# A change to a kernel

A Trainium2 kernel in Tile for eight cores. Each change is traced through the code before it is run; then its result is given, and at the end why.

## The inputs

From the reference program:

~~~python
kernel_name = 'mk_seq_postln_d1_jaxref_r8_73e5c8'
~~~

The reference program's inputs, by name, type and shape, before any split over the cores:

~~~text
L0_attn_x: bfloat16 [2, 1024, 256]
L0_attn_w_dkv: bfloat16 [256, 64]
L0_attn_w_kr: bfloat16 [256, 64]
L0_attn_w_uk: bfloat16 [64, 2048]
L0_attn_w_uv: bfloat16 [64, 2048]
L0_attn_w_dq: bfloat16 [256, 192]
L0_attn_w_qr: bfloat16 [192, 1024]
L0_attn_w_uq: bfloat16 [192, 2048]
L0_attn_w_o: bfloat16 [2048, 256]
L0_ffn_w1: bfloat16 [682, 256]
L0_ffn_w3: bfloat16 [682, 256]
L0_ffn_w2: bfloat16 [256, 682]
~~~

## The kernel

This version passes the check below.

~~~python
import numpy as np
import ml_dtypes
from contextlib import ExitStack
import concourse.bass as bass
import concourse.tile as tile
from concourse import mybir
BF = mybir.dt.bfloat16
HF = mybir.dt.float16
F32 = mybir.dt.float32
ACT = mybir.ActivationFunctionType
ALU = mybir.AluOpType
AX = mybir.AxisListType
S = 1024
D = 256
TOK = 256
HID = 682
HS = 86
SHIFT = 70.0
SCALE = float(1.0 / np.sqrt(np.float32(192.0)))
EPS = 1e-5
R_LO = float(np.exp(-80.0))
R_HI = float(np.exp(70.0))
BIAS = -SHIFT
ALL8 = ("core_a", "core_b", "hbm")
def input_shard_spec():
    return {
        "L0_attn_x": ("core_a", None, None),
        "L0_attn_w_uq": (None, ALL8),
        "L0_attn_w_uk": (None, ALL8),
        "L0_attn_w_uv": (None, ALL8),
        "L0_attn_w_o": (ALL8, None),
        "L0_ffn_w2": (ALL8, None),
    }
def _tables():
    inv = 1.0 / 10000.0 ** (np.arange(0, 64, 2, dtype=np.float32) / 64.0)
    ang = np.arange(S, dtype=np.float32)[:, None] * inv[None, :].astype(np.float32)
    cc = np.repeat(np.cos(ang).T, 2, axis=0)
    ss = np.repeat(np.sin(ang).T, 2, axis=0)
    ss[0::2] *= -1.0
    full = np.stack([np.concatenate([cc, cc]), np.concatenate([ss, ss])], axis=1)
    keys = np.concatenate([full[0:64, 0], full[0:64, 1]], axis=0)
    return np.ascontiguousarray(full).astype(np.float16), np.ascontiguousarray(keys).astype(np.float16)
def kernel(tc: tile.TileContext, ins: dict, outs: list) -> None:
    nc = tc.nc
    x = ins["L0_attn_x"]
    g = lambda n: ins["L0_attn_" + n]
    f = lambda n: ins["L0_ffn_" + n]
    out = outs[0]
    groups = [list(range(8))]
    full_np, keys_np = _tables()
    table = nc.inline_tensor(full_np, name="rope_tab")
    ktable = nc.inline_tensor(keys_np, name="rope_keys")
    eye_h = nc.inline_tensor(np.eye(128, dtype=np.float16), name="eye_h")
    eye_b = nc.inline_tensor(np.eye(128, dtype=ml_dtypes.bfloat16), name="eye_b")
    mk = np.ones((8, 128), np.float32)
    mk[7, 0:6] = 0.0
    mask_t = nc.inline_tensor(mk, name="mask_t")
    with ExitStack() as es:
        cp = es.enter_context(tc.sbuf_pool(name="const", bufs=1))
        wp = es.enter_context(tc.sbuf_pool(name="work", bufs=2))
        qp = es.enter_context(tc.sbuf_pool(name="qp", bufs=4))
        ppool = es.enter_context(tc.sbuf_pool(name="pt", bufs=5))
        psS = es.enter_context(tc.psum_pool(name="psS", bufs=2))
        psB = es.enter_context(tc.psum_pool(name="psB", bufs=1))
        xb = [cp.tile([128, 4, 256], BF, name=f"xb{i}") for i in range(2)]
        eyeb = cp.tile([128, 128], BF, name="eyeb")
        eyeh = cp.tile([128, 128], HF, name="eyeh")
        wuqs = cp.tile([96, 2, 256], BF, name="wuqs")
        wuks = cp.tile([64, 256], BF, name="wuks")
        wk = cp.tile([128, 2, 128], BF, name="wk")
        wdq = cp.tile([128, 2, 192], BF, name="wdq")
        kt = cp.tile([128, S], HF, name="kt")
        qt = cp.tile([128, 2, TOK], HF, name="qt")
        cols = ((0, 256), (256, 640), (640, 1024))
        wqr = [cp.tile([96, 2, hi - lo], BF, name=f"wqr{lo}") for lo, hi in cols]
        wqrs = [cp.tile([96, 2, hi - lo], BF, name=f"wqrs{lo}") for lo, hi in cols]
        wuvs = cp.tile([64, 256], BF, name="wuvs")
        wos = cp.tile([128, 2, 256], BF, name="wos")
        w13 = cp.tile([HS, 2, 256], BF, name="w13")
        w2s = cp.tile([32, 688], BF, name="w2s")
        xo = cp.tile([128, 2, 256], BF, name="xo")
        mask = cp.tile([128, 1], F32, name="mask")
        nc.sync.dma_start(out=xb[0][:], in_=x[0, 0:512].rearrange("(t p) d -> p t d", p=128))
        nc.scalar.dma_start(out=eyeb[:], in_=eye_b[:, :])
        nc.sync.dma_start(out=xb[1][:], in_=x[0, 512:1024].rearrange("(t p) d -> p t d", p=128))
        nc.scalar.dma_start(out=wuqs[:], in_=g("w_uq").rearrange("(r p) n -> p r n", p=96))
        nc.scalar.dma_start(out=wuks[:], in_=g("w_uk")[:, :])
        nc.sync.dma_start(out=wk[:, :, 0:64], in_=g("w_kr").rearrange("(c p) n -> p c n", p=128))
        nc.scalar.dma_start(out=wdq[:], in_=g("w_dq").rearrange("(c p) n -> p c n", p=128))
        nc.sync.dma_start(out=wk[:, :, 64:128], in_=g("w_dkv").rearrange("(c p) n -> p c n", p=128))
        nc.sync.dma_start(out=wqr[0][:], in_=g("w_qr")[:, 0:256].rearrange("(r p) n -> p r n", p=96))
        nc.sync.dma_start(out=kt[:, 0:512], in_=ktable[:, 0:512])
        nc.sync.dma_start(out=kt[:, 512:1024], in_=ktable[:, 512:1024])
        pid = nc.sync.partition_id()
        off = (pid % 4) * TOK
        nc.sync.dma_start(out=qt[:], in_=table[:, :, bass.ds(off, TOK)])
        hoff = nc.s_assert_within(pid * HS - (pid // 7) * 6, 0, HID - HS,
                                  skip_runtime_bounds_check_because="pid <= 7, and pid // 7 takes the last slice back to HID - HS")
        nc.sync.dma_start(out=wqr[1][:], in_=g("w_qr")[:, 256:640].rearrange("(r p) n -> p r n", p=96))
        nc.gpsimd.memset(w2s[:, 602:608], 0.0)
        for i, n in enumerate(("w1", "w3")):
            nc.sync.dma_start(out=w13[:, i, :], in_=f(n)[bass.ds(hoff, HS), :])
        nc.sync.dma_start(out=wqr[2][:], in_=g("w_qr")[:, 640:1024].rearrange("(r p) n -> p r n", p=96))
        nc.sync.dma_start(out=w2s[:, 0:602], in_=f("w2")[:, 0:602])
        nc.sync.dma_start(out=w2s[:, 608:688], in_=f("w2")[:, 602:682])
        nc.sync.dma_start(out=mask[:], in_=mask_t[bass.ds(pid, 1), :].rearrange("a p -> p a"))
        nc.sync.dma_start(out=wuvs[:], in_=g("w_uv")[:, :])
        nc.sync.dma_start(out=wos[:], in_=g("w_o").rearrange("(h p) n -> p h n", p=128))
        nc.sync.dma_start(out=eyeh[:], in_=eye_h[:, :])
        nc.sync.dma_start(out=xo[:], in_=x[0, bass.ds(off, TOK), :].rearrange("(t p) d -> p t d", p=128))
        mhalf = cp.tile([128, 1], F32, name="mhalf")
        nc.gpsimd.memset(mhalf[:], -0.5)
        ones = cp.tile([128, 128], F32, name="ones")
        nc.gpsimd.memset(ones[:], 1.0)
        z = cp.tile([128, 512], BF, name="z")
        nc.vector.memset(z[:], 0.0)
        warm = cp.tile([128, 1], F32, name="warm")
        nc.scalar.activation(warm[:], mhalf[:], ACT.Exp)
        es.enter_context(tc.manual_schedule(engines={mybir.EngineType.PE, mybir.EngineType.Activation, mybir.EngineType.DVE, mybir.EngineType.Pool}))
        def s_tile(dt=F32):
            return psS.tile([128, 2, 512], dt, name="ps_s")
        def bank(tag, shape, dt=F32):
            return psB.tile(shape, dt, name="ps_" + tag)
        def keep_warm(n, tag):
            zp = bank(tag, [128, 512])
            for _ in range(n):
                nc.tensor.matmul(zp[:], z[:, 0:128], z[:], start=True, stop=True)
        keep_warm(8, "C")
        pid_pe = nc.tensor.partition_id()
        off_pe = (pid_pe % 4) * TOK
        def swap(dst, src, eng):
            d = dst.rearrange("p (i two) -> p i two", two=2)
            v = src.rearrange("p (i two) -> p i two", two=2)
            for b in range(2):
                eng.tensor_copy(d[:, :, b], v[:, :, 1 - b])
        wks = cp.tile([128, 2, 128], BF, name="wks")
        for c in range(2):
            nc.gpsimd.tensor_copy(wks[:, c, 0:64], wk[:, c, 0:64])
            swap(wks[:, c, 64:128], wk[:, c, 0:64], nc.gpsimd)
        def swap_qr(i):
            for r in range(2):
                swap(wqrs[i][:, r], wqr[i][:, r], nc.gpsimd)
        swap_qr(0)
        wqk_all = cp.tile([96, 8, 256], HF, name="wqk_all")
        wvo_all = cp.tile([128, 8, 256], HF, name="wvo_all")
        wqk_own = cp.tile([96, 256], HF, name="wqk_own")
        tT = cp.tile([128, 512], BF, name="tT")
        xT = cp.tile([128, 2, S], BF, name="xT")
        def x_t(n):
            for c in range(2):
                p = s_tile(BF)[:, 0, :] if n == 0 else bank("AO"[c], [128, 512], BF)[:]
                for t in range(4):
                    nc.tensor.transpose(p[:, t * 128:(t + 1) * 128], xb[n][:, t, c * 128:(c + 1) * 128], eyeb[:])
                (nc.scalar.copy if c else nc.vector.tensor_copy)(xT[:, c, n * 512:(n + 1) * 512], p)
        x_t(0)
        p = bank("L", [128, 512], BF)
        for h in range(2):
            for r in range(2):
                nc.tensor.transpose(p[:, h * 192 + r * 96:h * 192 + r * 96 + 96], wuqs[:, r, h * 128:(h + 1) * 128], eyeb[0:96, 0:96])
        for h in range(2):
            nc.tensor.transpose(p[:, 384 + h * 64:448 + h * 64], wuks[:, h * 128:(h + 1) * 128], eyeb[0:64, 0:64])
        nc.vector.tensor_copy(tT[:], p[:])
        x_t(1)
        p = bank("L", [96, 2, 128])
        for h in range(2):
            for r in range(2):
                nc.tensor.matmul(p[:, r, h * 64:h * 64 + 64], tT[:, h * 192 + r * 96:h * 192 + r * 96 + 96],
                                 tT[:, 384 + h * 64:448 + h * 64], start=True, stop=True)
        nc.vector.tensor_copy(wqk_own[:], p[:].rearrange("p r n -> p (r n)"))
        with tc.collective(replica_groups=groups, shared_outs=[wqk_all[:]], sems=1) as cc:
            inc = cc.remote_dma_broadcast_einops(wqk_all[:], wqk_own[:], remote_sem=cc.sems[0], repeat="R p f -> S p R f")
            cc.wait_inc(cc.sems[0], inc, acquire=[wqk_all[:]])
        swap_qr(1)
        swap_qr(2)
        kn = cp.tile([128, S], HF, name="kn")
        pk = [s_tile()[:, 0, :] for _ in range(2)]
        for n in range(2):
            for c in range(2):
                nc.tensor.matmul(pk[n], wks[:, c, :], xT[:, c, n * 512:(n + 1) * 512], start=c == 0, stop=c == 1)
        ta = wp.tile([128, S], HF, name="kta")
        def rope_k(n):
            c = slice(n * 512, (n + 1) * 512)
            nc.vector.tensor_tensor(out=ta[:, c], in0=pk[n], in1=kt[:, c], op=ALU.mult)
            nc.vector.tensor_tensor(out=kn[0:64, c], in0=ta[0:64, c], in1=ta[64:128, c], op=ALU.add)
        rope_k(0)
        rope_k(1)
        cq = cp.tile([96, 2, TOK], HF, name="cq")
        pc = bank("A", [96, 2, 256])
        for m in range(2):
            for c in range(2):
                nc.tensor.matmul(pc[:, m, :], wdq[:, c, m * 96:m * 96 + 96], xT[:, c, bass.ds(off_pe, TOK)], start=c == 0, stop=c == 1)
        nc.scalar.copy(cq[:], pc[:])
        pl = [bank(t, [128, 512])[:] for t in "OC"]
        for n in range(2):
            for c in range(2):
                nc.tensor.matmul(pl[n], wk[:, c, :], xT[:, c, n * 512:(n + 1) * 512], start=c == 0, stop=c == 1)
            nc.scalar.copy(kn[64:128, n * 512:(n + 1) * 512], pl[n][64:128])
        v1 = cp.tile([128, 8, 65], HF, name="v1")
        nc.gpsimd.memset(v1[:, :, 64:65], 1.0)
        def values():
            pv = bank("C", [128, 8, 64])
            for t in range(8):
                for c in range(2):
                    nc.tensor.matmul(pv[:, t, :], xT[:, c, t * 128:(t + 1) * 128], wk[:, c, 64:128], start=c == 0, stop=c == 1)
            nc.scalar.copy(v1[:, :, 0:64], pv[:])
        qh = [cp.tile([128, 2, 2, 128], HF, name=f"qh{j}") for j in range(8)]
        def rope_q(j, tag="A"):
            part_j = 0 if j < 2 else 1 if j < 5 else 2
            lo = j * 128 - cols[part_j][0]
            ab = bank(tag, [128, 2, 256])
            for k, w in enumerate((wqr[part_j], wqrs[part_j])):
                for r in range(2):
                    nc.tensor.matmul(ab[:, k, :], w[:, r, lo:lo + 128], cq[:, r, :], start=r == 0, stop=r == 1)
            if j == 3:
                src = qp.tile([128, 2, 256], HF, name="qab")
                nc.scalar.copy(src[:], ab[:])
            else:
                src = ab
            tq = qp.tile([128, 2, 256], HF, name="qta")
            nc.vector.tensor_tensor(out=tq[:], in0=src[:], in1=qt[:], op=ALU.mult)
            for i in range(2):
                t = tq[i * 64:i * 64 + 64].rearrange("p k (b q) -> p k b q", b=2)
                (nc.vector if j < 2 else nc.gpsimd).tensor_tensor(out=qh[j][0:64, :, i, :], in0=t[:, 0], in1=t[:, 1], op=ALU.add)
        partners = {}
        def rope_mm(j, copy):
            part_j = 1 if j < 5 else 2
            lo = j * 128 - cols[part_j][0]
            a = bank("A", [128, 256])
            for r in range(2):
                nc.tensor.matmul(a[:], wqr[part_j][:, r, lo:lo + 128], cq[:, r, :], start=r == 0, stop=r == 1)
            ab = qp.tile([128, 2, 256], HF, name="qab")
            copy(ab[:, 0], a[:])
            for i in range(2):
                nc.sync.dma_start(out=ab[i::2, 1], in_=ab[1 - i::2, 0])
            partners[j] = ab
        def rope_fin(j):
            tq = qp.tile([128, 2, 256], HF, name="qta")
            nc.vector.tensor_tensor(out=tq[:], in0=partners[j][:], in1=qt[:], op=ALU.mult)
            for i in range(2):
                t = tq[i * 64:i * 64 + 64].rearrange("p k (b q) -> p k b q", b=2)
                nc.gpsimd.tensor_tensor(out=qh[j][0:64, :, i, :], in0=t[:, 0], in1=t[:, 1], op=ALU.add)
        def lat_q(j, tag="L"):
            pq = bank(tag, [128, 2, 128])
            for r in range(2):
                nc.tensor.matmul(pq[:], wqk_all[:, j, r * 128:(r + 1) * 128], cq[:, r, :], start=r == 0, stop=r == 1)
            copy = nc.scalar.copy if j < 1 else nc.vector.tensor_copy
            for i in range(2):
                copy(qh[j][64:128, :, i, :], pq[i * 64:i * 64 + 64])
        olat = [cp.tile([128, 8, 2, 64], HF, name=f"olat{b}") for b in range(2)]
        rsum = cp.tile([128, 2, 8, 2], F32, name="rsum")
        pts, pos, accs, oTs = {}, {}, {}, {}
        def chunk(i):
            return i // 16, (i // 2) % 8, i % 2
        def scores(i):
            b, j, kh = chunk(i)
            ps = psS.tile([128, 4, 256], F32, name="ps_s")
            for kb in range(4):
                kk = (kh * 4 + kb) * 128
                nc.tensor.matmul(ps[:, kb, :], kn[:, kk:kk + 128], qh[j][:, b].rearrange("p i q -> p (i q)"), start=True, stop=True)
            pt = ppool.tile([128, 4, 2, 128], BF, name="ptile")
            nc.scalar.activation(pt[:].rearrange("p k i q -> p k (i q)"), ps[:], ACT.Exp, bias=BIAS, scale=SCALE)
            pts[i] = pt
        def pv(i):
            b, j, kh = chunk(i)
            if kh == 0:
                pos[0] = bank("A" if i == 30 else "O", [128, 2, 65])
            po = pos[0]
            pt = pts.pop(i)
            for u in range(2):
                for kb in range(4):
                    nc.tensor.matmul(po[:, u, :], pt[:, kb, u, :], v1[:, kh * 4 + kb, :], start=kh == 0 and kb == 0 and u == 0, stop=kh == 1 and kb == 3 and u == 1)
            if kh == 1:
                normalize(po, b, j)
        def normalize(po, b, j):
            l = rsum[:, b, j, :]
            nc.vector.reciprocal(l, po[:, :, 64])
            nc.vector.tensor_tensor(out=olat[b][:, j], in0=po[:, :, 0:64], in1=l.unsqueeze(2).to_broadcast([128, 2, 64]), op=ALU.mult)
        def o_t(b, js, tag):
            p = bank(tag, [128, len(js), 128], HF)
            for u, j in enumerate(js):
                nc.tensor.transpose(p[:, u, :], olat[b][:, j].rearrange("p h l -> p (h l)"), eyeh[:])
            oT = wp.tile([128, len(js), 128], HF, name=f"oT{len(js)}")
            nc.vector.tensor_copy(oT[:], p[:])
            for u, j in enumerate(js):
                oTs[b, j] = oT[:, u, :]
        def proj(b, js):
            if js[0] == 0:
                accs[b] = bank("C", [128, 256])
                nc.tensor.matmul(accs[b][:], eyeb[:], xo[:, b, :], start=True, stop=False)
            for j in js:
                nc.tensor.matmul(accs[b][:], oTs.pop((b, j)), wvo_all[:, j, :], start=False, stop=j == 7)
        sc = cp.tile([128, 8], F32, name="sc")
        neg = cp.tile([128, 3], F32, name="neg")
        part = cp.tile([128, 3], F32, name="part")
        part_all = cp.tile([128, 8, 3], F32, name="part_all")
        up_own = cp.tile([128, 344], BF, name="up_own")
        up_all = cp.tile([128, 8, 344], BF, name="up_all")
        dn_own = cp.tile([128, 192], BF, name="dn_own")
        dn_all = cp.tile([128, 8, 192], BF, name="dn_all")
        nc.gpsimd.memset(dn_own[:, 160:192], 0.0)
        w13T = cp.tile([128, 4, 768], BF, name="w13T")
        nc.gpsimd.memset(w13T[:, :, 688:768], 0.0)
        wuvT = cp.tile([128, 128], BF, name="wuvT")
        wvo_own = cp.tile([128, 256], HF, name="wvo_own")
        q13 = cp.tile([HS, 2, 256], BF, name="q13")
        q2 = cp.tile([32, 688], BF, name="q2")
        def gather(dst, src):
            with tc.collective(replica_groups=groups, shared_outs=[dst[:]], sems=1) as cc:
                inc = cc.remote_dma_broadcast_einops(dst[:], src[:], remote_sem=cc.sems[0], repeat="R p f -> S p R f")
                cc.wait_inc(cc.sems[0], inc, acquire=[dst[:]])
        nc.gpsimd.memset(part[:], 0.0)
        def abs_sum(i):
            src, n = ((w13[:, 0, :], HS), (w13[:, 1, :], HS), (w2s[:], 32))[i]
            with nc.allow_low_precision(reason="fp32 sums"):
                nc.vector.tensor_reduce(part[0:n, i:i + 1], src, axis=AX.X, op=ALU.add, apply_absolute_value=True)
            if i == 2:
                nc.gpsimd.tensor_scalar(out=part[:, 0:2], in0=part[:, 0:2], scalar1=mask[:, 0:1], scalar2=None, op0=ALU.mult)
                gather(part_all, part)
        def wvo_a():
            p = bank("C", [128, 128], BF)
            for h in range(2):
                nc.tensor.transpose(p[:, h * 64:h * 64 + 64], wuvs[:, h * 128:(h + 1) * 128], eyeb[0:64, 0:64])
            nc.vector.tensor_copy(wuvT[:], p[:])
        def wvo_b():
            p = bank("C", [128, 256])
            for h in range(2):
                nc.tensor.matmul(p[h * 64:h * 64 + 64, :], wuvT[:, h * 64:h * 64 + 64], wos[:, h, :], start=True, stop=True)
            nc.vector.tensor_copy(wvo_own[:], p[:])
            gather(wvo_all, wvo_own)
        tot = cp.tile([128, 3], F32, name="tot")
        def totals():
            nc.vector.tensor_reduce(tot[:], part_all[:].rearrange("p r k -> p k r"), axis=AX.X, op=ALU.add)
        def scales():
            p3 = bank("C", [128, 3])
            nc.tensor.matmul(p3[:], ones[:], tot[:], start=True, stop=True)
            nc.vector.tensor_scalar(out=sc[:, 0:3], in0=p3[:], scalar1=1.0 / (HID * D), scalar2=None, op0=ALU.mult)
            nc.vector.tensor_scalar(out=sc[:, 3:6], in0=sc[:, 0:3], scalar1=0.5, scalar2=None, op0=ALU.mult)
            nc.vector.tensor_scalar(out=neg[:], in0=sc[:, 0:3], scalar1=-0.5, scalar2=None, op0=ALU.mult)
            nc.vector.tensor_tensor(out=sc[:, 6:7], in0=sc[:, 0:1], in1=sc[:, 1:2], op=ALU.mult)
            nc.vector.tensor_tensor(out=sc[:, 6:7], in0=sc[:, 6:7], in1=sc[:, 5:6], op=ALU.mult)
        los = [cp.tile([128, n], BF, name=f"lo{i}") for i, n in enumerate((256, 256, 688))]
        his = [cp.tile([128, n], BF, name=f"hi{i}") for i, n in enumerate((256, 256, 688))]
        q_ops = ((w13[:, 0, :], q13[:, 0, :], HS), (w13[:, 1, :], q13[:, 1, :], HS), (w2s[:], q2[:], 32))
        def quant(i, step):
            src, dst, n = q_ops[i]
            lo, hi = los[i][0:n], his[i][0:n]
            if step == 0:
                nc.vector.tensor_scalar(out=lo, in0=src, scalar1=neg[0:n, i:i + 1], scalar2=None, op0=ALU.is_lt)
            elif step == 1:
                nc.vector.tensor_scalar(out=hi, in0=src, scalar1=sc[0:n, 3 + i:4 + i], scalar2=None, op0=ALU.is_gt)
            else:
                nc.vector.tensor_tensor(out=dst, in0=hi, in1=lo, op=ALU.subtract)
        def ffn_a():
            p = bank("L", [128, 4, HS], BF)
            for i in range(2):
                for c in range(2):
                    nc.tensor.transpose(p[:, c * 2 + i, :], q13[:, i, c * 128:(c + 1) * 128], eyeb[0:HS, 0:HS])
            nc.vector.tensor_copy(up_own[:], p[:].rearrange("p a b -> p (a b)"))
            gather(up_all, up_own)
            for a in range(4):
                nc.gpsimd.tensor_copy(w13T[:, a, 0:688].rearrange("p (r h) -> p r h", r=8), up_all[:, :, a * HS:(a + 1) * HS])
        def ffn_b():
            p = bank("L", [128, 6, 32], BF)
            for k in range(6):
                m = min(128, 688 - k * 128)
                nc.tensor.transpose(p[0:m, k, :], q2[:, k * 128:k * 128 + m], eyeb[0:32, 0:32])
            nc.vector.tensor_copy(dn_own[:, 0:160], p[:, 0:5, :].rearrange("p a b -> p (a b)"))
            nc.vector.tensor_copy(dn_own[0:48, 160:192], p[0:48, 5, :])
            gather(dn_all, dn_own)
        epsb = cp.tile([128, 1], F32, name="epsb")
        nc.gpsimd.memset(epsb[:], EPS)
        def act_table(func):
            junk = wp.tile([128, 1], F32, name="junk")
            nc.scalar.activation(junk[:], ones[:, 0:1], func)
        def ln_stats(src, on_act=False):
            st = wp.tile([128, 6], F32, name="st")
            mv = wp.tile([128, 2], F32, name="mv")
            nc.vector.bn_stats(st[:], src)
            nc.vector.bn_aggr(mv[:], st[:])
            rs = wp.tile([128, 1], F32, name="rs")
            if on_act:
                sd = wp.tile([128, 1], F32, name="sd")
                nc.scalar.activation(sd[:], mv[:, 1:2], ACT.Sqrt, bias=epsb[:])
                nc.vector.reciprocal(rs[:], sd[:])
                return mv, rs
            ve = wp.tile([128, 1], F32, name="ve")
            nc.vector.tensor_scalar(out=ve[:], in0=mv[:, 1:2], scalar1=EPS, scalar2=None, op0=ALU.add)
            nc.gpsimd.tensor_tensor(out=rs[:], in0=ve[:], in1=mhalf[:, 0:1], op=ALU.pow)
            return mv, rs
        def ln_apply(dst, src, mv, rs):
            nc.vector.tensor_scalar(out=dst, in0=src, scalar1=mv[:, 0:1], scalar2=rs[:], op0=ALU.subtract, op1=ALU.mult)
        every = [cp.tile([128, 8, 256], BF, name=f"every{b}") for b in range(2)]
        y = [cp.tile([128, 256], BF, name=f"y{b}") for b in range(2)]
        flag = cp.tile([128, 1], F32, name="flag")
        flag_all = cp.tile([128, 8, 1], F32, name="flag_all")
        st8 = {}
        def t_stats(b, on_act=False):
            st8[b, "ln"] = ln_stats(accs[b][:], on_act)
        def t_apply(b):
            x1h = wp.tile([128, 256], HF, name="x1h")
            ln_apply(x1h[:], accs[b][:], *st8[b, "ln"])
            st8[b, "x1h"] = x1h
        def t_tr(b):
            x1T = wp.tile([128, 2, 128], HF, name="x1T")
            p = bank("L", [128, 2, 128], HF)
            for c in range(2):
                nc.tensor.transpose(p[:, c, :], st8[b, "x1h"][:, c * 128:(c + 1) * 128], eyeh[:])
            nc.vector.tensor_copy(x1T[:], p[:])
            st8[b, "x1T"] = x1T
            st8[b, "gT"] = wp.tile([128, 6, 128], BF, name="gT")
        def t_up(b, n, wide, tag="A"):
            x1T = st8[b, "x1T"]
            p = s_tile()[:, :, 0:256] if wide else bank(tag, [128, 2, 256])[:]
            for kk in range(2):
                k = n * 2 + kk
                for i in range(2):
                    for c in range(2):
                        nc.tensor.matmul(p[:, i, kk * 128:(kk + 1) * 128], w13T[:, c * 2 + i, k * 128:(k + 1) * 128], x1T[:, c, :], start=c == 0, stop=c == 1)
            th = qp.tile([128, 256], F32, name="th")
            st8[b, n] = p, th
            nc.scalar.activation(th[:], p[:, 0, :], ACT.Tanh, scale=sc[:, 3:4])
        def t_gate(b, n):
            (p, th), gT = st8[b, n], st8[b, "gT"]
            nc.vector.scalar_tensor_tensor(out=th[:], in0=th[:], scalar=1.0, in1=p[:, 0, :], op0=ALU.add, op1=ALU.mult)
            nc.vector.scalar_tensor_tensor(out=gT[:, 2 * n:2 * n + 2, :].rearrange("p k t -> p (k t)"), in0=th[:], scalar=sc[:, 6:7], in1=p[:, 1, :], op0=ALU.mult, op1=ALU.mult)
        def t_down(b, on_act=False, order=range(6)):
            gT = st8[b, "gT"]
            p = bank("L", [128, 256])
            nc.tensor.matmul(p[:], eyeh[:], st8[b, "x1h"][:], start=True, stop=False)
            for k in order:
                nc.tensor.matmul(p[:], gT[:, k, :], dn_all[:, :, k * 32:(k + 1) * 32], start=False, stop=k == order[-1])
            st8[b, "p2"], st8[b, "ln2"] = p, ln_stats(p[:], on_act)
        def t_out(b):
            ln_apply(y[b][:], st8[b, "p2"][:], *st8[b, "ln2"])
        def flags():
            ok = wp.tile([128, 16, 2], F32, name="ok")
            l = rsum[:].rearrange("p b j i -> p (b j i)")
            o = ok[:].rearrange("p a b -> p (a b)")
            nc.vector.tensor_scalar(out=o, in0=l, scalar1=R_LO, scalar2=None, op0=ALU.is_ge)
            nc.vector.scalar_tensor_tensor(out=o, in0=l, scalar=R_HI, in1=o, op0=ALU.is_le, op1=ALU.mult)
            with nc.allow_low_precision(reason="0 or 1"):
                nc.vector.tensor_reduce(flag[:], o, axis=AX.X, op=ALU.min)
        def send(b, parts=1):
            rows = out[:, :, :].flatten_outer_dims().rearrange("(r b p) n -> b p r n", r=8, b=2)[b]
            n = 128 // parts
            cuts = [slice(i * n, (i + 1) * n) for i in range(parts)]
            with tc.collective(replica_groups=groups, shared_outs=[every[b][:]], sems=parts) as cc:
                incs = [cc.remote_dma_broadcast_einops(every[b][c], y[b][c], remote_sem=m, repeat="R p f -> S p R f") for c, m in zip(cuts, cc.sems)]
                for c, m, inc in zip(cuts, cc.sems, incs):
                    cc.wait_inc(m, inc, acquire=[every[b][c]])
            for c in cuts:
                nc.sync.dma_start(out=rows[c], in_=every[b][c])
        rope_q(0)
        lat_q(0)
        rope_q(1, "O")
        values()
        scores(0)
        lat_q(1)
        abs_sum(0)
        scores(1)
        rope_q(2)
        abs_sum(1)
        fill = {
            0: [(lat_q, 2), (rope_q, 3)], 1: [(lat_q, 3), (rope_mm, 4, nc.scalar.copy)], 2: [(rope_mm, 5, nc.vector.tensor_copy), (abs_sum, 2), (wvo_a,)],
            3: [(lat_q, 4), (rope_fin, 4)], 4: [(rope_mm, 6, nc.scalar.copy), (wvo_b,)], 5: [(lat_q, 5), (rope_fin, 5)],
            6: [(rope_mm, 7, nc.vector.tensor_copy), (totals,)], 7: [(lat_q, 6), (rope_fin, 6)], 8: [(scales,)], 9: [(lat_q, 7), (rope_fin, 7), (quant, 0, 0)],
            10: [(o_t, 0, (0, 1), "A"), (quant, 0, 1), (quant, 0, 2)], 11: [(proj, 0, (0, 1)), (quant, 1, 0), (quant, 1, 1)],
            12: [(o_t, 0, (2, 3), "A"), (quant, 1, 2)], 13: [(proj, 0, (2, 3)), (ffn_a,), (quant, 2, 0)], 14: [(o_t, 0, (4, 5), "A"), (quant, 2, 1)],
            15: [(proj, 0, (4, 5)), (quant, 2, 2)], 16: [(ffn_b,)],
            17: [(o_t, 0, (6, 7), "A")], 18: [(proj, 0, (6, 7)), (t_stats, 0)], 19: [(t_apply, 0)], 20: [(o_t, 1, (0, 1), "A")],
            22: [(t_tr, 0), (proj, 1, (0, 1))], 23: [(t_up, 0, 0, False, "A")],
            24: [(t_up, 0, 1, False, "L"), (t_gate, 0, 0)], 25: [(t_up, 0, 2, False, "A"), (t_gate, 0, 1)], 26: [(o_t, 1, (2, 3), "L"), (t_gate, 0, 2)],
            27: [(t_down, 0), (proj, 1, (2, 3))], 28: [(o_t, 1, (4, 5), "A")], 29: [(proj, 1, (4, 5)), (t_out, 0), (send, 0)],
        }
        for i in range(32):
            if i + 2 < 32:
                scores(i + 2)
            late = i != 31 and (i % 2 or i == 30)
            if late:
                pv(i)
            for fn, *a in fill.get(i, ()):
                fn(*a)
            if not late:
                pv(i)
        act_table(ACT.Sqrt)
        o_t(1, (6, 7), "L")
        proj(1, (6, 7))
        keep_warm(7, "O")
        t_stats(1, True)
        act_table(ACT.Tanh)
        t_apply(1)
        t_tr(1)
        flags()
        gather(flag_all, flag)
        x1T, gT = st8[1, "x1T"], st8[1, "gT"]
        hs, ths, h3s = [], [], {}
        for n in range(3):
            hs.append([s_tile()[:, 0, 0:256] if n < 2 else bank("A", [128, 256])[:], bank("OCL"[n], [128, 256])[:]])
        for n, i in ((0, 0), (1, 0), (0, 1), (2, 0), (2, 1), (1, 1)):
            h = hs[n][i]
            for kk in range(2):
                k = n * 2 + kk
                for c in range(2):
                    nc.tensor.matmul(h[:, kk * 128:(kk + 1) * 128], w13T[:, c * 2 + i, k * 128:(k + 1) * 128], x1T[:, c, :], start=c == 0, stop=c == 1)
        for n in range(3):
            h = hs[n]
            th = qp.tile([128, 256], BF, name="thb")
            nc.scalar.activation(th[:], h[0], ACT.Tanh, scale=sc[:, 3:4])
            ths.append(th)
        def gate_a(n):
            nc.vector.scalar_tensor_tensor(out=ths[n][:], in0=ths[n][:], scalar=1.0, in1=hs[n][0], op0=ALU.add, op1=ALU.mult)
        def gate_b(n):
            o = gT[:, 2 * n:2 * n + 2, :].rearrange("p k t -> p (k t)")
            if n in h3s:
                nc.vector.tensor_tensor(out=o, in0=ths[n][:], in1=h3s[n][:], op=ALU.mult)
            else:
                nc.vector.scalar_tensor_tensor(out=o, in0=ths[n][:], scalar=sc[:, 6:7], in1=hs[n][1], op0=ALU.mult, op1=ALU.mult)
        gate_a(0)
        gate_a(1)
        for n in (2, 1):
            h3s[n] = qp.tile([128, 256], BF, name="h3s")
            nc.scalar.activation(h3s[n][:], hs[n][1], ACT.Copy, scale=sc[:, 6:7])
        act_table(ACT.Sqrt)
        gate_b(0)
        gate_a(2)
        gate_b(2)
        gate_b(1)
        good = wp.tile([128, 1], F32, name="good")
        nc.vector.tensor_reduce(good[:], flag_all[:, :, 0], axis=AX.X, op=ALU.min)
        t_down(1, True, (0, 1, 4, 5, 2, 3))
        pg = bank("C", [1, 1])
        nc.tensor.matmul(pg[:], good[:], ones[:, 0:1], start=True, stop=True)
        t_out(1)
        ngood = cp.tile([1, 1], mybir.dt.int32, name="ngood")
        nc.vector.tensor_copy(ngood[:], pg[:])
        send(1, 2)
        count = nc.values_load(ngood[0:1, 0:1], min_val=0, max_val=128)
        with tc.If(count < 128):
            for b in range(2):
                for j in range(8):
                    po = bank("O", [128, 2, 65])
                    for i in range(2):
                        ps = s_tile()
                        for n in range(2):
                            nc.tensor.matmul(ps[:, n, :], qh[j][:, b, i, :], kn[:, n * 512:(n + 1) * 512], start=True, stop=True)
                        mx = wp.tile([128, 1], F32, name="mx")
                        nc.vector.tensor_reduce(mx[:], ps[:].rearrange("p n k -> p (n k)"), axis=AX.X, op=ALU.max)
                        nm = wp.tile([128, 1], F32, name="nm")
                        nc.vector.tensor_scalar(out=nm[:], in0=mx[:], scalar1=-SCALE, scalar2=None, op0=ALU.mult)
                        pe = wp.tile([128, 8, 128], BF, name="pe")
                        nc.scalar.activation(pe[:].rearrange("p k q -> p (k q)"), ps[:].rearrange("p n k -> p (n k)"), ACT.Exp, bias=nm[:], scale=SCALE)
                        pp = bank("A", [128, 8, 128], BF)
                        for kb in range(8):
                            nc.tensor.transpose(pp[:, kb, :], pe[:, kb, :], eyeb[:])
                        pt = wp.tile([128, 8, 128], BF, name="pt2")
                        nc.vector.tensor_copy(pt[:], pp[:])
                        for kb in range(8):
                            nc.tensor.matmul(po[:, i, :], pt[:, kb, :], v1[:, kb, :], start=kb == 0, stop=kb == 7)
                    normalize(po, b, j)
                for m in range(4):
                    o_t(b, (2 * m, 2 * m + 1), "L")
                    proj(b, (2 * m, 2 * m + 1))
                t_stats(b)
                t_apply(b)
                t_tr(b)
                for n in range(3):
                    t_up(b, n, False)
                    t_gate(b, n)
                t_down(b)
                t_out(b)
                send(b)
~~~

## The check

Each version is built for the chip and then run in the instruction-level simulator with its race detector on. The run must end, and the outputs must be finite and agree with the reference within bounds. A version can fail by a data race, a semaphore race, a deadlock, NaN or inf, wrong values, a read of memory that it has not written, or a refusal by the build. The simulator fills memory that was never written with NaN and refuses most reads of bytes that still belong to an earlier tile. Tile gives a tile its slot at its first write; tiles of one tag take their slots in the order in which the code first writes them, while other ready work may be reordered; a deadlock over slots is found when the kernel is built. The race detector takes semaphore waits and drains, with what follows from them, as order. Queue order serves between TensorE's matmuls and transposes, except in the row-tile case below; on another engine it does not order a compute instruction's write after an earlier compute instruction's read, whatever the distance. It also counts as data races, when nothing orders them, two engines on one PSUM bank and 32-partition quadrant, reads included; two matmuls from different row tiles of one tiling mode into one bank and quadrant; and two Pool instructions in which different Q7 cores both read or both write the same 16 partitions, the cores being counted from each operand's start partition. A wait on an engine's compute instruction covers its earlier compute instructions. Most reads of SBUF or PSUM bytes last written under another tensor's name are refused, padding included.

## Change 1, to the kernel above

~~~diff
--- before.py
+++ after.py
@@ -238,7 +238,7 @@
             nc.vector.tensor_tensor(out=tq[:], in0=partners[j][:], in1=qt[:], op=ALU.mult)
             for i in range(2):
                 t = tq[i * 64:i * 64 + 64].rearrange("p k (b q) -> p k b q", b=2)
-                nc.gpsimd.tensor_tensor(out=qh[j][0:64, :, i, :], in0=t[:, 0], in1=t[:, 1], op=ALU.add)
+                (nc.vector if j in (4, 5, 6) else nc.gpsimd).tensor_tensor(out=qh[j][0:64, :, i, :], in0=t[:, 0], in1=t[:, 1], op=ALU.add)
         def lat_q(j, tag="L"):
             pq = bank(tag, [128, 2, 128])
             for r in range(2):
@@ -331,7 +331,7 @@
         def totals():
             nc.vector.tensor_reduce(tot[:], part_all[:].rearrange("p r k -> p k r"), axis=AX.X, op=ALU.add)
         def scales():
-            p3 = bank("C", [128, 3])
+            p3 = bank("L", [128, 3])
             nc.tensor.matmul(p3[:], ones[:], tot[:], start=True, stop=True)
             nc.vector.tensor_scalar(out=sc[:, 0:3], in0=p3[:], scalar1=1.0 / (HID * D), scalar2=None, op0=ALU.mult)
             nc.vector.tensor_scalar(out=sc[:, 3:6], in0=sc[:, 0:3], scalar1=0.5, scalar2=None, op0=ALU.mult)
@@ -461,13 +461,13 @@
         rope_q(2)
         abs_sum(1)
         fill = {
-            0: [(lat_q, 2), (rope_q, 3)], 1: [(lat_q, 3), (rope_mm, 4, nc.scalar.copy)], 2: [(rope_mm, 5, nc.vector.tensor_copy), (abs_sum, 2), (wvo_a,)],
+            0: [(lat_q, 2), (rope_q, 3)], 1: [(lat_q, 3), (rope_mm, 4, nc.scalar.copy)], 2: [(rope_mm, 5, nc.vector.tensor_copy), (wvo_a,)],
             3: [(lat_q, 4), (rope_fin, 4)], 4: [(rope_mm, 6, nc.scalar.copy), (wvo_b,)], 5: [(lat_q, 5), (rope_fin, 5)],
-            6: [(rope_mm, 7, nc.vector.tensor_copy), (totals,)], 7: [(lat_q, 6), (rope_fin, 6)], 8: [(scales,)], 9: [(lat_q, 7), (rope_fin, 7), (quant, 0, 0)],
-            10: [(o_t, 0, (0, 1), "A"), (quant, 0, 1), (quant, 0, 2)], 11: [(proj, 0, (0, 1)), (quant, 1, 0), (quant, 1, 1)],
-            12: [(o_t, 0, (2, 3), "A"), (quant, 1, 2)], 13: [(proj, 0, (2, 3)), (ffn_a,), (quant, 2, 0)], 14: [(o_t, 0, (4, 5), "A"), (quant, 2, 1)],
-            15: [(proj, 0, (4, 5)), (quant, 2, 2)], 16: [(ffn_b,)],
-            17: [(o_t, 0, (6, 7), "A")], 18: [(proj, 0, (6, 7)), (t_stats, 0)], 19: [(t_apply, 0)], 20: [(o_t, 1, (0, 1), "A")],
+            6: [(rope_mm, 7, nc.vector.tensor_copy)], 7: [(lat_q, 6), (rope_fin, 6)], 8: [(abs_sum, 2)], 9: [(rope_fin, 7), (lat_q, 7)],
+            10: [(o_t, 0, (0, 1), "A")], 11: [(proj, 0, (0, 1)), (totals,)], 12: [(o_t, 0, (2, 3), "A"), (scales,)],
+            13: [(proj, 0, (2, 3)), (quant, 0, 0), (quant, 0, 1)], 14: [(o_t, 0, (4, 5), "A"), (quant, 0, 2), (quant, 1, 0)],
+            15: [(proj, 0, (4, 5)), (quant, 1, 1), (quant, 1, 2)], 16: [(ffn_a,), (quant, 2, 0)],
+            17: [(o_t, 0, (6, 7), "A"), (quant, 2, 1)], 18: [(proj, 0, (6, 7)), (t_stats, 0), (quant, 2, 2)], 19: [(t_apply, 0), (ffn_b,)], 20: [(o_t, 1, (0, 1), "A")],
             22: [(t_tr, 0), (proj, 1, (0, 1))], 23: [(t_up, 0, 0, False, "A")],
             24: [(t_up, 0, 1, False, "L"), (t_gate, 0, 0)], 25: [(t_up, 0, 2, False, "A"), (t_gate, 0, 1)], 26: [(o_t, 1, (2, 3), "L"), (t_gate, 0, 2)],
             27: [(t_down, 0), (proj, 1, (2, 3))], 28: [(o_t, 1, (4, 5), "A")], 29: [(proj, 1, (4, 5)), (t_out, 0), (send, 0)],
~~~

### Trace

**Step 1, the hunks in order.**
(a) `rope_fin`: for j = 4, 5, 6 the two adds move from Pool to VectorE. They touch `qta` tiles and `qh[j][0:64]`.
(b) `scales`: the `[128, 3]` PSUM tile moves from tag C to tag L.
(c) `fill`: `abs_sum 2` moves 2→8, `totals` 6→11, `scales` 8→12. The quant steps move from 9–15 to 13–18, `ffn_a` 13→16, `ffn_b` 16→19. At 9, `rope_fin 7` now precedes `lat_q 7`. Tags C and L, `part`, `part_all`, `tot`, `sc`, `neg`, `q13`, `q2`, and the gather order are touched.

**Step 2, operands of the VectorE adds.** `tq[i * 64:i * 64 + 64].rearrange("p k (b q) -> p k b q", b=2)` gives `t[:, 0]` and `t[:, 1]` of shape [64, 2, 128]. Both are fp16 in SBUF and both start at partition 0 (i=0) or 64 (i=1). The output `qh[j][0:64, :, i, :]` is [64, 2, 128] from partition 0. Could the two-input hang rule of VectorE apply? The Trainium skill's VectorE page puts the hazard on two SBUF inputs that start in different quadrants. Here both inputs of each add start at the same partition, so none of these adds is such an instruction. An fp16 elementwise add is not a reduction, so no low-precision check is involved.

**Step 3, slots of `qta` (bufs=4).** First writes in order: rope_q(0) slot 0, rope_q(1) slot 1, rope_q(2) slot 2, rope_q(3) slot 3, fin4 slot 0, fin5 slot 1, fin6 slot 2, fin7 slot 3. Does a new VectorE reader get its tile overwritten? Nothing with name `qta` follows fin7, so the tiles now read on VectorE are never reused in that pool. Slot 2's earlier reader is Pool (rope_q(2), j=2) and its next writer is VectorE (fin6). That is a tracked release across engines, and the release depends on all accessors. It was already so before the change.

**Step 4, does each `qh[j]` arrive before its scores?** `scores(i + 2)` at trip i uses j = ((i+2)//2) % 8.
- j=4: scores(8) at trip 6; fin4 and lat_q 4 at trip 3.
- j=5: scores(10) at trip 8; both at trip 5.
- j=6: scores(12) at trip 10; both at trip 7.
- j=7: scores(14) at trip 12; both at trip 9.

The swap at trip 9 puts fin7 first. It writes rows 0:64 and `lat_q` writes rows 64:128, so the results are disjoint.

Can VectorE block for ever in fin6? At trip 7 it waits for the DMAs of `partners[6]`, hence for ScalarE's copy at trip 4. ScalarE's copy follows exp(6), which needs scores(6), which needs `qh[3]`. That comes from rope_q(3) at trip 0 and lat_q(3) at trip 1. No edge leads back to VectorE at trip 7 or later.

**Step 5, bank C.** Tag C order is now values, wvo_a (2), wvo_b (4), then `accs[0]` at 11. It lives through `proj` at 13, 15 and 18, `t_stats` at 18 and `t_apply` at 19. A `scales` at trip 12 on tag C would have asked for a slot that `accs[0]` holds until 19, with PE in fixed order. The line `p3 = bank("L", [128, 3])` avoids that request. The count of banks is unchanged: psS 2×2 plus A, O, C, L makes 8.

**Step 6, bank L.** The writes in order: lat_q 7 (9), scales (12), ffn_a (16), ffn_b (19), t_tr 0 (22), t_up (24). Is any of these open when the next one starts? lat_q 7 is closed by its two VectorE copies at 9. `p3` is read once, by `in0=p3[:]`; the later lines read `sc`. ffn_a's tile is closed by the copy into `up_own`, and ffn_b's by the two copies into `dn_own`. `dn_own[0:48, 160:192]` takes only the 48 rows that k=5 wrote (688−640), so no unwritten PSUM row is read. Each release depends on work already issued on VectorE, so no slot cycle forms. Since the next PE writer waits for the release, PE and VectorE do not meet in the bank.

The single matmul into `p3` has `start=True`. The Trainium skill's PSUM page says this clears the bits of the bank over the quadrants written; no accumulation group is open in L at 12, so nothing is lost.

**Step 7, `part` to `sc`.** `nc.gpsimd.memset(part[:], 0.0)` is before the loop. abs_sum(0) and (1) write columns 0 and 1 before the loop, and abs_sum(2) writes column 2 at 8. There the Pool line masks columns 0:2 once and `gather(part_all, part)` follows. `totals` at 11 reads `part_all` acquired by `cc.wait_inc(..., acquire=[dst[:]])`, and `scales` at 12 reads `tot`. The values are as before.

**Step 8, quant order.** `neg` and `sc` are written at 12.
- Trip 13: (0,0), (0,1).
- Trip 14: (0,2), (1,0).
- Trip 15: (1,1), (1,2).
- Trip 16: ffn_a, then (2,0).
- Trip 17: (2,1).
- Trip 18: (2,2).
- Trip 19: ffn_b.

ffn_a reads both halves of `q13`, finished at 14 and 15. ffn_b reads `q2`, finished at 18. Every (i, step) pair occurs exactly once: nine in all. `w13T` is filled in ffn_a at 16 and first read at 23; its columns 688:768 are zeroed by memset. `dn_all` is gathered at 19 and read at 27. `sc[:, 3:4]` and `sc[:, 6:7]` are first read at 23 and 24. No read precedes its writer.

**Step 9, gathers across cores.** The order is now wqk, wvo (4), part (8), up (16), dn (19), flag or send later. All cores run the same order, and each broadcasts before `wait_inc`. Could PE at 12, waiting for `tot`, hold back a peer's part? A peer's part needs only work up to trip 8, and its wvo gather needs only work up to trip 4. Neither hangs on trip 12 of another core. At 18 the Pool `pow` of `t_stats` stands behind the up gather and the `w13T` copies. `t_apply` at 19 waits for it, while the up data depends on trip 16 of each peer. The chain runs forward only. Each gather opens its own `sems=1`; how the builder numbers them is not printed.

**Step 10, Pool neighbours.** Removing fin4–6 leaves rope_q(3), wvo gather, mask multiply, part gather, fin7, up gather, copies. fin7 with i=1 reads partitions 64:128 of `tq` counted from 64, so by cores 0–3, whereas the mask multiply reads 64:128 of `part` by cores 4–7. Are those two a Q7 pair without order? They touch different tensors, and between them stands the part gather, whose send needs the multiply's result and whose `wait_inc` precedes fin7 in the code. The engine carrying that wait is not printed, so this closes on distinct bytes rather than on the wait. rope_q(3) against the multiply is firmer: by trip 8 VectorE has passed normalize for j=3, which depended through PE on that Pool add. Both adds of fin7 write 0:64 with the same cores.

**Step 11, weighing.** No fault was found. The riskiest new access is the `p3` write into bank L while `accs[0]` stands open in C. It is closed by `bank("L", ...)` together with lat_q 7's copies at 9 and ffn_a at 16. What remains open is the unseen placement of collective waits. The forecast is a pass.

Verdict before the run: it passes the check (chance of passing: 90 in 100).

### Result

The version passed the check.

## Why change 1 passed

A near version deadlocked:

~~~text
concourse.bass_interp.DeadlockException: Deadlock detected!
Tile ps_C_713 (needed by I-714, InstMatmult from kernel.py::335) is waiting for a slot of tag 'ps_C' (without tag= or offset=, a tile's tag is its name) of pool 'psB' (bufs=1); all of that tag's slots are held by ps_C_696.
If the tiles on a line above must be live at the same time, raise bufs= for their tag or give some of them another tag.
Core 0, ins I-715, InstTensorScalarPtr from kernel.py::336 deadlocked waiting for instruction I-714, InstMatmult from kernel.py::335 to complete in instruction I-715
[cut]
~~~

From that version to this one:

~~~diff
--- before.py
+++ after.py
@@ -332,5 +332,5 @@
             nc.vector.tensor_reduce(tot[:], part_all[:].rearrange("p r k -> p k r"), axis=AX.X, op=ALU.add)
         def scales():
-            p3 = bank("C", [128, 3])
+            p3 = bank("L", [128, 3])
             nc.tensor.matmul(p3[:], ones[:], tot[:], start=True, stop=True)
             nc.vector.tensor_scalar(out=sc[:, 0:3], in0=p3[:], scalar1=1.0 / (HID * D), scalar2=None, op0=ALU.mult)
~~~

Moving `scales` in `fill` from trip 8 to trip 12 is where this could most easily have broken. `proj` at trip 11 opens `accs[0] = bank("C", [128, 256])`, and that tile is read until `t_apply` at trip 19. `psB` has `bufs=1`, so tag C has one slot. In the starting kernel `p3 = bank("C", [128, 3])` was safe because it came at trip 8, before `accs[0]` existed.

The near version kept tag C with the new trip. Its message says `ps_C_713`, needed by I-714, waits for a slot held by `ps_C_696`. The differing line makes `ps_C_713` the `p3` tile; the holder is `accs[0]`, the tile of tag C that the code first writes just before `p3`. With TensorE under `manual_schedule`, `proj` at 13, 15 and 18 stands behind that matmul, so `accs[0]` can never be released. The rule comes from the message and the code.

`p3 = bank("L", [128, 3])` removes the request. On tag L, `lat_q` 7 at trip 9 has been copied out, `ffn_a` comes only at 16, and `p3` has one reader, the first `tensor_scalar`. The data order also holds: `abs_sum` 2 at 8, `totals` at 11, `scales` at 12, first `quant` at 13.

On a chip. No chip run of this version is shown, and a pass in the simulator leaves that open.

The trace in hindsight. The forecast was right. Step 5 decided it: a tag C request at trip 12 meets `accs[0]`, held until 19; the near run confirms a deadlock on that tag. Step 6 closed tag L.

Step 8 is false in "`sc[:, 3:4]` and `sc[:, 6:7]` are first read at 23 and 24". `quant` (0, 1) reads `sc[:, 3:4]` at trip 13; outside `scales`, only `sc[:, 6:7]` waits until 24. Trip 13 still follows 12.

Step 11 left the placement of collective waits open, and step 10 their engine. By default `cc.wait_inc` executes nothing; later accesses to the `acquire=` buffer wait. Step 10's order through `normalize` is a guess: the mask multiply uses columns 0:2, while `abs_sum` 2 writes column 2. Step 10 is also wrong to close fin7 against the multiply on distinct bytes: the check counts the 16-partition groups that different Q7 cores both read or both write, whatever the tensor, so that pair needs an order. The pass settles these points for the check alone.

To carry over. When a call that takes a PSUM tile is moved to a later trip under a manual schedule, list which tile holds its tag's slot at the new trip, and check that its release does not depend on instructions queued behind the moved one.
